# A change to a kernel

A Trainium2 kernel in Tile. Each change is traced through the code before it is run; then its result is given, and at the end why.

## The inputs

The reference program's inputs, by name, type and shape:

~~~text
L0_attn_a_x: float32 [2, 2048, 256]
L0_attn_a_gamma: float32 [256]
L0_attn_a_w_qkva: float32 [768, 256]
L0_attn_b_W_q: float32 [256, 1024]
L0_attn_b_W_k: float32 [256, 1024]
L0_attn_b_W_v: float32 [256, 1024]
L0_attn_b_W_o: float32 [1024, 256]
L0_ffn_W1: float32 [1024, 256]
L0_ffn_b1: float32 [1024]
L0_ffn_W2: float32 [256, 1024]
L0_ffn_b2: float32 [256]
~~~

## The kernel

This version passes the check below. Parts that the changes do not touch are left out, as marked.

~~~python
from contextlib import ExitStack
import concourse.bass as bass
import concourse.tile as tile
from concourse import mybir
from concourse.masks import make_identity, make_upper_triangular
from concourse._compat import with_exitstack
FP = mybir.dt.float32
AF = mybir.ActivationFunctionType
ALU = mybir.AluOpType
AX = mybir.AxisListType
P = 128
B, T, D = 2, 2048, 256
ND = D // P
FF = 4 * D
NF = FF // P
H, DK = 16, 64
NPR = H * DK // P
NCH = B * T // P
CPB = T // P
BC = 4
BT = BC * P
NBLK = T // BT
CH = 64
SQ = 32
NQ = P // SQ
HF, HB, HD, HK = NF // 2, BT // 2, D // 2, H * DK // 2
LN_EPS = 1e-5
RMS_EPS = 1e-12
# ... lines 29 to 44 left out
):
    nc = tc.nc
    xf = x.rearrange("b t d -> (b t) d")
    of = out.rearrange("b t d -> (b t) d")
    const = ctx.enter_context(tc.tile_pool(name="const", bufs=1))
    psum_pool = ctx.enter_context(tc.tile_pool(name="psum", bufs=1, space=bass.MemoryType.PSUM))
    rings = {"ps": list(range(8))}
    def bank(shape, name, tag="ps"):
        ring = rings[tag]
        ring.append(ring.pop(0))
        return psum_pool.tile(shape, FP, tag=f"bank{ring[-1]}", bufs=1, name=name)
    def three_rings():
        order = rings["ps"]
        rings.update(ps=order[:4], uT=order[4:6], oT=order[6:])
    x_sb = const.tile([P, NCH, D], FP, name="x_sb")
    b1_sb = const.tile([P, NF], FP, name="b1_sb")
    b2_sb = const.tile([P, D], FP, name="b2_sb")
    wq = const.tile([P, ND, H * DK], FP, tag="wq", name="wq")
    wk = const.tile([P, ND, H * DK], FP, tag="wk", name="wk")
    wv = const.tile([P, ND, H * DK], FP, tag="wv", name="wv")
    wo = const.tile([P, NPR, D], FP, name="wo")
    ident = const.tile([P, P], FP, name="ident")
    mask2 = const.tile([P, CH], FP, name="mask2")
    mhalf = const.tile([P, BC], FP, name="mhalf")
    wq_t = const.tile([P, 3, HK], FP, tag="wq_t", name="wq_t")
    wk_t = const.tile([P, 3, HK], FP, tag="wk_t", name="wk_t")
    wv_t = const.tile([P, 3, HK], FP, tag="wv_t", name="wv_t")
    norm_pool = ctx.enter_context(tc.tile_pool(name="norm", bufs=2))
    front_ctx = ctx.enter_context(ExitStack())
    early = front_ctx.enter_context(tc.tile_pool(name="early", bufs=1))
    wqkva = early.tile([P, ND, 3 * D], FP, name="wqkva")
    gam = early.tile([P, ND], FP, name="gam")
    w1 = early.tile([P, ND, FF], FP, name="w1")
    w2 = early.tile([P, NF, D], FP, name="w2")
    w1_s = early.tile([P, 3, HF * P], FP, name="w1_s")
    w2_t3 = early.tile([P, 3, HF, HD], FP, name="w2_t3")
    blocks = [b * CPB + k * BC for k in range(NBLK) for b in range(B)]
    def rows(ap, g0, n):
        return ap[g0 * P : (g0 + n) * P, :].rearrange("(c p) d -> p c d", p=P)
# ... lines 84 to 87 left out
    for part in (2, 1, 0):
# ... lines 89 to 95 left out
    for g0 in blocks[3:]:
# ... lines 97 to 100 left out
    mask = early.tile([P, P], FP, name="mask")
# ... lines 102 to 109 left out
    ones = early.tile([P, P], FP, name="ones")
# ... lines 111 to 114 left out
    def chunks(g0, n=BC):
        return list(range(g0, g0 + n))
    def norm_stats(pool, cs, rms=False, bias=False, between=None):
        n, g0 = len(cs), cs[0]
        st = pool.tile([P, BC, 6], FP, tag="st", name=f"st{g0}")
        mv = pool.tile([P, BC, 2], FP, tag="mv", name=f"mv{g0}")
        rs = pool.tile([P, BC], FP, tag="rs", name=f"rs{g0}")
        for c, g in enumerate(cs):
            nc.vector.bn_stats(st[:, c, :], x_sb[:, g, :])
            nc.vector.bn_aggr(mv[:, c, :], st[:, c, :])
            if between and c == n // 2 - 1:
                between()
        mean, var = mv[:, :n, 0], mv[:, :n, 1]
        r = rs[:, :n]
        if rms:
            nc.vector.tensor_scalar(r, var, LN_EPS, RMS_EPS * RMS_EPS / D, ALU.add, ALU.mult)
            nc.vector.tensor_tensor(r, r, var, ALU.max)
        else:
            nc.gpsimd.tensor_scalar_add(r, var, LN_EPS)
        nc.gpsimd.tensor_tensor(r, r, mhalf[:, :n], ALU.pow)
        nb = None
        if bias:
            nb = pool.tile([P, BC], FP, tag="nb", name=f"nb{g0}")
            nc.gpsimd.tensor_tensor(nb[:, :n], mean, r, ALU.mult)
            nc.gpsimd.tensor_scalar_mul(nb[:, :n], nb[:, :n], -1.0)
        return mv, rs, nb
    def norm_rows(pool, cs, stats, xn=None, **kw):
        mv, rs, nb = stats
        if xn is None:
            xn = pool.tile([P, len(cs), D], FP, tag="xn", name=f"xn{cs[0]}", **kw)
        for c, g in enumerate(cs):
            if nb is None:
                nc.vector.tensor_scalar(
                    xn[:, c, :], x_sb[:, g, :], mv[:, c, 0:1], rs[:, c : c + 1],
                    ALU.subtract, ALU.mult,
                )
            else:
# ... lines 152 to 154 left out
                )
        return xn
    def norm_turned(pool, cs, xn, rms=False, xnT=None, **kw):
        n, g0 = len(cs), cs[0]
        if xnT is None:
            xnT = pool.tile([P, ND, n * P], FP, tag="xnT", name=f"xnT{g0}", **kw)
        if not rms and ND * n * P <= 512:
            pt = bank([P, ND, n * P], f"pt{g0}")
            for d in range(ND):
                for c in range(n):
                    nc.tensor.transpose(
                        pt[:, d, c * P : (c + 1) * P], xn[:, c, d * P : (d + 1) * P], ident
                    )
            nc.scalar.copy(xnT, pt)
            return xnT
        xn = xn if isinstance(xn, list) else [xn]
        m = n // len(xn)
        for d in range(ND):
            pt = bank([P, n * P], f"pt{g0}_{d}")
            for c in range(n):
                nc.tensor.transpose(
                    pt[:, c * P : (c + 1) * P], xn[c // m][:, c % m, d * P : (d + 1) * P], ident
                )
            if rms:
                nc.scalar.activation(xnT[:, d, :], pt, AF.Copy, scale=gam[:, d : d + 1])
            else:
                nc.scalar.copy(xnT[:, d, :], pt)
        return xnT
    dram = ctx.enter_context(tc.tile_pool(name="dram", bufs=1, space=bass.MemoryType.DRAM))
    def squares_out(pool, nm, srcs, bufs):
        n = sum(src.shape[2] for src in srcs)
        sq = pool.tile([P, NQ, SQ, n], FP, tag="sq", bufs=bufs, name=f"sq{nm}")
        at = 0
        for src in srcs:
            to = sq[:, :, :, at : at + src.shape[2]].rearrange("p b j q -> p b q j")
            nc.vector.transpose(to, src)
            at += src.shape[2]
        dr = dram.tile([NQ, SQ, NQ, SQ * n], FP, tag=f"dsq{n}", bufs=6, name=f"dsq{nm}")
        nc.sync.dma_start(out=dr.rearrange("a i b c -> (a i) b c"), in_=sq.rearrange("p b j q -> p b (j q)"))
        return dr
    def squares_in(pool, nm, dr, bufs, tag="raw"):
        n = dr.shape[3] // SQ
        raw = pool.tile([P, P, n], FP, tag=tag, bufs=bufs, name=f"raw{nm}")
        for b in range(NQ):
            nc.sync.dma_start(
                out=raw[b * SQ : (b + 1) * SQ].rearrange("i (a j) q -> i a (j q)", a=NQ),
                in_=dr[:, :, b, :].rearrange("a i c -> i a c"),
            )
        return raw
    def norm_squares(pool, cs, xns, bufs, tag="raw", into=None):
        srcs = [xn.rearrange("t c (d b i) -> t b (c d) i", d=ND, b=NQ) for xn in xns]
        dr = squares_out(pool, f"xn{cs[0]}", srcs, bufs)
        return squares_in(pool, f"xn{cs[0]}", dr, into or bufs, tag)
    def norm_end(raw, xnT):
        nc.scalar.copy(
            xnT.rearrange("p d (c t) -> p d c t", t=P), raw.rearrange("p t (c d) -> p d c t", d=ND)
        )
        return xnT
    def ternary_sum(pool, w, name, on_vector):
        wf = w.rearrange("p c e -> p (c e)")
        n = wf.shape[1] // D
        part = pool.tile([P, n], FP, tag="part", name=f"part_{name}")
        if on_vector:
            nc.vector.tensor_reduce(
                part, wf.rearrange("p (a e) -> p a e", e=D), AX.X, ALU.add, apply_absolute_value=True
            )
            return part
        for k in range(n):
            size = pool.tile([P, D], FP, tag="abs", name=f"abs_{name}{k}")
            nc.scalar.activation(size, wf[:, k * D : (k + 1) * D], AF.Abs, accum_out=part[:, k : k + 1])
        return part
    def ternary_total(pool, part, name):
        tot = pool.tile([P, 1], FP, tag="tot", name=f"tot_{name}")
        nc.vector.tensor_reduce(tot, part, AX.X, ALU.add)
        return tot
    def ternary_scale(pool, w, tot, name):
        n = w.shape[1] * w.shape[2]
        pm = bank([P, 1], f"pm_{name}")
        nc.tensor.matmul(pm, lhsT=ones, rhs=tot, start=True, stop=True)
        hs = pool.tile([P, 1], FP, tag="hs", name=f"hs_{name}")
        nc.vector.tensor_scalar(hs, pm, 1.0 / (P * n), 1e-8, ALU.mult, ALU.max)
        nc.vector.tensor_scalar_mul(hs, hs, 0.5)
        nhs = pool.tile([P, 1], FP, tag="nhs", name=f"nhs_{name}")
        nc.vector.tensor_scalar_mul(nhs, hs, -1.0)
        return hs, nhs
    def ternary_part(pool, w, scale, part, name):
        hs, nhs = scale
        n = w.shape[1] * w.shape[2] // 4
        wf = w.rearrange("p c e -> p (c e)")[:, part * n : (part + 1) * n]
        t = pool.tile([P, n], FP, tag="t", name=f"t_{name}{part}")
        nc.vector.scalar_tensor_tensor(t, wf, hs, wf, ALU.is_gt, ALU.subtract)
        nc.vector.scalar_tensor_tensor(t, wf, nhs, t, ALU.is_lt, ALU.subtract)
        nc.gpsimd.tensor_tensor(wf, wf, t, ALU.subtract)
    def scan_part(pool, g0, n, xnT, e, last, between=None):
        nt = n * P
        ps = []
        for part in (2, 1, 0):
            pq = bank([P, BT], f"pq{g0}_{e}_{part}")
            col = part * D + e * P
            for d in range(ND):
                nc.tensor.matmul(
                    pq[:, :nt], lhsT=wqkva[:, d, col : col + P], rhs=xnT[:, d, :],
                    start=(d == 0), stop=(d == ND - 1),
                )
            ps.append(pq[:, :nt])
            if part == 2 and between:
                between()
        pa, pkv, pq = ps
        a = pool.tile([P, BT], FP, tag="a", name=f"a{g0}_{e}")
        nc.scalar.activation(a[:, :nt], pa, AF.Sigmoid)
        sc = pool.tile([P, BT], FP, tag="sc", name=f"sc{g0}_{e}")
        nc.vector.tensor_tensor_scan(sc[:, :nt], a[:, :nt], pkv, last.get(e, 0.0), ALU.mult, ALU.add)
        end = pool.tile([P, 1], FP, tag="end", bufs=6, name=f"end{g0}_{e}")
        nc.gpsimd.tensor_copy(end, sc[:, nt - 1 : nt])
        last[e] = end
        y = pool.tile([P, BT], FP, tag="y", name=f"y{g0}_{e}")
        nc.vector.tensor_tensor(y[:, :nt], sc[:, :nt], pq, ALU.mult)
        return y
    def scan_add(g0, n, ys):
        for e, y in enumerate(ys):
            py = bank([P, BC, P], f"py{g0}_{e}")
            for c in range(n):
                nc.tensor.transpose(py[:, c, :], y[:, c * P : (c + 1) * P], ident)
            xs = x_sb[:, g0 : g0 + n, e * P : (e + 1) * P]
            nc.vector.tensor_tensor(xs, xs, py[:, :n, :], ALU.add)
    def ffn_weights_in():
        lo, hi = slice(0, HF * P), slice(HF * P, FF)
        A11, A12, A21, A22 = w1[:, 0, lo], w1[:, 1, lo], w1[:, 0, hi], w1[:, 1, hi]
        S1, S2, S3, S4 = w1_s[:, 0, :], w1_s[:, 1, :], A21, w1_s[:, 2, :]
        nc.gpsimd.tensor_tensor(S1, A21, A22, ALU.add)
        nc.gpsimd.tensor_tensor(S2, S1, A11, ALU.subtract)
        nc.gpsimd.tensor_tensor(S3, A11, A21, ALU.subtract)
        nc.gpsimd.tensor_tensor(S4, A12, S2, ALU.subtract)
    def ffn_weights_out(first):
        lo, hi = slice(0, HF), slice(HF, NF)
        l, r = slice(0, HD), slice(HD, D)
        B11, B12, B21, B22 = w2[:, lo, l], w2[:, lo, r], w2[:, hi, l], w2[:, hi, r]
        T1, T2, T3, T4 = w2_t3[:, 0], w2_t3[:, 1], B12, w2_t3[:, 2]
        if first:
            nc.gpsimd.tensor_tensor(T1, B12, B11, ALU.subtract)
        else:
            nc.gpsimd.tensor_tensor(T2, B22, T1, ALU.subtract)
            nc.gpsimd.tensor_tensor(T3, B22, B12, ALU.subtract)
            nc.gpsimd.tensor_tensor(T4, B21, T2, ALU.subtract)
    kept = {}
    def ffn_weights_away():
        for nm, w in (("w1", w1), ("w1_s", w1_s), ("w2", w2), ("w2_t3", w2_t3)):
            kept[nm] = dram.tile(w.shape, FP, tag=f"d{nm}", name=f"d{nm}")
            nc.sync.dma_start(out=kept[nm], in_=w)
    def ffn_weights_back(w):
        for nm, t in w.items():
            flat = "p c e -> p (c e)" if len(t.shape) == 3 else "p c f e -> p (c f e)"
            t, k = t.rearrange(flat), kept[nm].rearrange(flat)
            for c in range(0, t.shape[1], 2 * D):
                nc.scalar.dma_start(out=t[:, c : c + 2 * D], in_=k[:, c : c + 2 * D])
                yield
    def weights_kv(w, t):
        l, r = slice(0, HK), slice(HK, H * DK)
        B11, B12, B21, B22 = w[:, 0, l], w[:, 0, r], w[:, 1, l], w[:, 1, r]
        T1, T2, T3, T4 = t[:, 0, :], t[:, 1, :], B12, t[:, 2, :]
        nc.gpsimd.tensor_tensor(T1, B12, B11, ALU.subtract)
        nc.gpsimd.tensor_tensor(T2, B22, T1, ALU.subtract)
        nc.gpsimd.tensor_tensor(T3, B22, B12, ALU.subtract)
        nc.gpsimd.tensor_tensor(T4, B21, T2, ALU.subtract)
    def ffn_rows(pool, g0, xnT, ts=None):
        if ts is None:
            t = pool.tile([P, 4, HB], FP, tag="xT", bufs=1, name=f"xT{g0}")
            ts = [t[:, i, :] for i in range(4)]
        l, r = slice(0, HB), slice(HB, BT)
        B11, B12, B21, B22 = xnT[:, 0, l], xnT[:, 0, r], xnT[:, 1, l], xnT[:, 1, r]
        T1, T2, T3, T4 = ts
        nc.gpsimd.tensor_tensor(T1, B12, B11, ALU.subtract)
        nc.gpsimd.tensor_tensor(T2, B22, T1, ALU.subtract)
        nc.gpsimd.tensor_tensor(T3, B22, B12, ALU.subtract)
        nc.gpsimd.tensor_tensor(T4, B21, T2, ALU.subtract)
        return xnT, ts
    def ffn_in(g0, rhs, hT, tags=("ps", "ps", "ps"), apart=False):
        xnT, (T1, T2, T3, T4) = rhs
        l, r = slice(0, HB), slice(HB, BT)
        lo, hi = slice(0, HF * P), slice(HF * P, FF)
        A11, A12, S3, A22 = w1[:, 0, lo], w1[:, 1, lo], w1[:, 0, hi], w1[:, 1, hi]
        S1, S2, S4 = w1_s[:, 0, :], w1_s[:, 1, :], w1_s[:, 2, :]
        B11, B21, B22 = xnT[:, 0, l], xnT[:, 1, l], xnT[:, 1, r]
        X, Y, Z = {}, {}, {}
        def product(at, a, name, tag, A, Bm):
            new = a not in at
            if new:
                at[a] = bank([P, 2, HB], f"h{name}{g0}_{a}", tag)
            for j in range(2):
                f = 2 * a + j
                nc.tensor.matmul(
                    at[a][:, j, :], lhsT=A[:, f * P : (f + 1) * P], rhs=Bm,
                    start=(new and j == 0), stop=True, skip_group_check=True,
                )
        def C(i, k, a):
            return hT[a + (2 if i == 2 else 0)][:, :, l if k == 1 else r]
        def gelu(i, k, a, src=None):
            for j in range(2):
                f = 2 * a + j + (HF if i == 2 else 0)
                out = C(i, k, a)[:, j, :]
                nc.scalar.activation(
                    out, out if src is None else src[:, j, :], AF.Gelu, bias=b1_sb[:, f : f + 1]
                )
        def p1(a):
            product(X, a, "x", tags[0], A11, B11)
            nc.scalar.copy(C(1, 1, a), X[a])
            if apart:
                nc.vector.tensor_tensor(C(1, 1, a), C(1, 1, a), Y[a], ALU.add)
        def p2(a):
            product(Y, a, "y", tags[1], A12, B21)
            if apart:
                return
            nc.vector.tensor_tensor(C(1, 1, a), C(1, 1, a), Y[a], ALU.add)
            if a == 1:
                gelu(1, 1, 0)
        def p6(a):
            product(X, a, "x", tags[0], S2, T2)
            nc.scalar.copy(C(1, 2, a), X[a])
            if apart:
                gelu(1, 1, a)
            elif a == 0:
                gelu(1, 1, 1)
        def p5(a):
            product(Z, a, "z", tags[2], S1, T1)
            nc.vector.tensor_copy(C(2, 2, a), Z[a])
        def p7(a):
            product(X, a, "x", tags[0], S3, T3)
            nc.vector.tensor_tensor(C(2, 2, a), C(2, 2, a), X[a], ALU.add)
            gelu(2, 2, a)
        def p3(a):
            product(Z, a, "z", tags[2], S4, B22)
            nc.vector.tensor_tensor(C(1, 2, a), C(1, 2, a), Z[a], ALU.add)
            if a == 1 or apart:
                gelu(1, 2, a)
        def p4(a):
            product(X, a, "x", tags[0], A22, T4)
            if a == 0 and not apart:
                gelu(1, 2, a)
            gelu(2, 1, a, X[a])
# ... lines 394 to 400 left out
        for p, a in order:
            p(a)
            yield
    def ffn_out(sums, g0, hT, store=False, tags=("ps", "ps", "ps")):
        l, r = slice(0, HB), slice(HB, BT)
        A11, A12 = [h[:, :, l] for h in hT[:2]], [h[:, :, l] for h in hT[2:]]
        A21, A22 = [h[:, :, r] for h in hT[:2]], [h[:, :, r] for h in hT[2:]]
        cl, cr = slice(0, HD), slice(HD, D)
        lo, hi = slice(0, HF), slice(HF, NF)
        B11, B21, B22, T3 = w2[:, lo, cl], w2[:, hi, cl], w2[:, hi, cr], w2[:, lo, cr]
        T1, T2, T4 = (w2_t3[:, i] for i in range(3))
        banks = {}
        def combine(out, a, b, op):
            for h in range(2):
                nc.vector.tensor_tensor(out[h], a[h], b[h], op)
        def product(name, tag, A, Bm, i, k):
            new = name not in banks
            if new:
                banks[name] = bank([P, 2, HD], f"o{name}{g0}", tag)
            for c in range(2):
                for f in range(HF):
                    nc.tensor.matmul(
                        banks[name][:, c, :], lhsT=A[f // 2][:, f % 2, c * P : (c + 1) * P], rhs=Bm[:, f, :],
                        start=(new and c == 0 and f == 0), stop=(f == HF - 1), skip_group_check=True,
                    )
            g = g0 + 2 * (i - 1)
            xs = x_sb[:, g : g + 2, cl if k == 1 else cr]
            nc.vector.tensor_tensor(xs, xs, banks[name], ALU.add)
        def room():
            t = next(sums)
            return [t[:, :2, :], t[:, 2:, :]]
        S1, S2 = room(), room()
        combine(S1, A21, A22, ALU.add)
        combine(S2, S1, A11, ALU.subtract)
        yield
        product("x", tags[0], A11, B11, 1, 1)
        S3, S4 = room(), room()
        combine(S3, A11, A21, ALU.subtract)
        combine(S4, A12, S2, ALU.subtract)
        yield
        product("z", tags[2], S1, T1, 2, 2)
        yield
        product("x", tags[0], S2, T2, 1, 2)
        yield
        product("y", tags[1], A12, B21, 1, 1)
        yield
        product("x", tags[0], S3, T3, 2, 2)
        yield
        product("z", tags[2], S4, B22, 1, 2)
        if store:
            nc.sync.dma_start(out=rows(of, g0, 2), in_=x_sb[:, g0 : g0 + 2, :])
        yield
        product("x", tags[0], A22, T4, 2, 1)
        if store:
            nc.sync.dma_start(out=rows(of, g0 + 2, 2), in_=x_sb[:, g0 + 2 : g0 + 4, :])
    def hidden_sums(pool, g0):
        t = pool.tile([P, 4, HF, HB], FP, tag="hS", bufs=1, name=f"hS{g0}")
        return (t[:, i] for i in range(4))
    def ffn_bias(g0):
        xs = x_sb[:, g0 : g0 + BC, :]
        nc.gpsimd.tensor_tensor(xs, xs, b2_sb.unsqueeze(1).to_broadcast([P, BC, D]), ALU.add)
    def hidden(pool, g0):
        t = pool.tile([P, NF, BT], FP, tag="hT", bufs=1, name=f"hT{g0}")
        return [t[:, 2 * i : 2 * i + 2, :] for i in range(NF // 2)]
    def run(steps, n=None):
        for _ in steps if n is None else zip(range(n), steps):
            pass
    def front(scan_pool, ffn_pool, tern_pool, then, later):
        last = [{} for _ in range(B)]
        units = [(blocks[0], 2), (blocks[0] + 2, 2)] + [(g0, BC) for g0 in blocks[1:]]
        st, xn, xnT, ys, fst, fn = {}, {}, {}, {}, {}, {}
        def s_(u, bias=True, between=None):
            g0, n = units[u]
            st[u] = norm_stats(scan_pool, chunks(g0, n), rms=True, bias=bias, between=between)
        def r_(u):
            xn[u] = norm_rows(scan_pool, chunks(*units[u]), st.pop(u))
        def t_(u):
            xnT[u] = norm_turned(scan_pool, chunks(*units[u]), xn.pop(u), rms=True)
        def q_(u, e, between=None):
            g0, n = units[u]
            ys.setdefault(u, []).append(scan_part(scan_pool, g0, n, xnT[u], e, last[g0 // CPB], between))
        def a_(u):
            scan_add(*units[u], ys.pop(u))
        def fs_(i):
            fst[i] = norm_stats(ffn_pool, chunks(blocks[i]), bias=True)
        def fr_(i):
            fn[i] = norm_rows(ffn_pool, chunks(blocks[i]), fst.pop(i), bufs=1)
        def ft_(i):
            fn[i] = norm_turned(ffn_pool, chunks(blocks[i]), fn[i], bufs=1)
        def fw_(i):
            fn[i] = ffn_rows(ffn_pool, blocks[i], fn[i])
        def tern(w, scale, part):
            ternary_part(tern_pool, w, scale, part, "w1" if w is w1 else "w2")
        scales = {}
        def quarters_1():
            scales[1] = ternary_scale(tern_pool, w1, tot1, "w1")
            tern(w1, scales[1], 0)
            tern(w1, scales[1], 1)
        def quarters_2():
            scales[2] = ternary_scale(tern_pool, w2, tot2, "w2")
            tern(w2, scales[2], 0)
        s_(0, bias=False)
        r_(0)
        s_(1, bias=False)
        r_(1)
        t_(0)
        q_(0, 0)
        s_(2)
        t_(1)
        q_(0, 1)
        tot1 = ternary_total(tern_pool, ternary_sum(tern_pool, w1, "w1", True), "w1")
        r_(2)
        q_(1, 0)
        s_(3)
        a_(0)
        t_(2)
        q_(1, 1)
        r_(3)
        q_(2, 0, quarters_1)
        sum2 = ternary_sum(tern_pool, w2, "w2", False)
        s_(4)
        a_(1)
        tern(w1, scales[1], 2)
        t_(3)
        q_(2, 1)
        r_(4)
        tern(w1, scales[1], 3)
        ffn_weights_in()
        tot2 = ternary_total(tern_pool, sum2, "w2")
        q_(3, 0)
        fs_(0)
        a_(2)
        t_(4)
        q_(3, 1, quarters_2)
        fr_(0)
        tern(w2, scales[2], 1)
        q_(4, 0)
        fs_(1)
        a_(3)
        tern(w2, scales[2], 2)
        ft_(0)
        q_(4, 1)
        fw_(0)
        tern(w2, scales[2], 3)
        for i in range(len(blocks)):
            u = i + 4
            g0 = blocks[i]
            hT = hidden(ffn_pool, g0)
            if i > 2 and i - 3 < len(later):
                later[i - 3]()
            if i == 2:
                ffn_weights_away()
            steps = ffn_in(g0, fn.pop(i), hT)
            run(steps, 4)
            if i == 0:
                ffn_weights_out(True)
                ffn_weights_out(False)
            elif i + 1 == len(blocks):
                then[0]()
            def middle():
                run(steps, 3)
                if u < len(units):
                    a_(u)
            def outputs():
                run(steps, 2)
                if i + 1 < len(blocks):
                    fr_(i + 1)
                else:
                    then[1]()
                if i > 0 and u + 1 < len(units):
                    r_(u + 1)
                run(steps, 2)
            def rest():
                nonlocal steps
                middle()
                run(steps)
                steps = ffn_out(hidden_sums(ffn_pool, g0), g0, hT)
                outputs()
            if i == 0:
                s_(5, between=rest)
            else:
                rest()
            run(steps, 1)
            if i + 1 < len(blocks):
                ft_(i + 1)
                fw_(i + 1)
                ffn_bias(blocks[i + 1])
                if i == 0:
                    r_(5)
                elif i == 1:
                    ffn_bias(blocks[0])
            else:
                then[2]()
            run(steps, 2)
            if u + 1 < len(units):
                t_(u + 1)
            run(steps)
            if u + 1 < len(units):
                q_(u + 1, 0)
            if i + 2 < len(blocks):
                fs_(i + 2)
            if u + 2 < len(units):
                s_(u + 2)
            if u + 1 < len(units):
                q_(u + 1, 1)
    def attention(keep, pool, state, last):
        halves = [slice(0, CH), slice(CH, P)]
        def feats(h, p):
            return slice(p * P + h * DK, p * P + (h + 1) * DK)
        steps = [(b, n) for n in range(CPB) for b in range(B)]
        d = [dict() for _ in steps]
        before = {}
        act, dve = nc.scalar.copy, nc.vector.tensor_copy
        def pair_sums(n):
            x = pairs[n]
            S = pool.tile([P, 4, P], FP, tag="S", bufs=1, name=f"S{n}")
            l, r = slice(0, P), slice(P, 2 * P)
            x11, x12, x21, x22 = x[:, 0, l], x[:, 1, l], x[:, 0, r], x[:, 1, r]
            for o, a, b_, op in (
                (S[:, 0, :], x21, x22, ALU.add), (S[:, 1, :], S[:, 0, :], x11, ALU.subtract),
                (S[:, 2, :], x11, x21, ALU.subtract), (S[:, 3, :], x12, S[:, 1, :], ALU.subtract),
            ):
                nc.gpsimd.tensor_tensor(o, a, b_, op)
            pairs[n] = x, S
        class Seven:
            def __init__(self, n, nm, tag):
                x, S = pairs[n]
                self.n, self.nm, self.tag = n, nm, tag
                l, r = slice(0, P), slice(P, 2 * P)
                lo, hi = slice(0, HK), slice(HK, 2 * HK)
                w, c = {"qT": (wq, wq_t), "kN": (wk, wk_t), "vN": (wv, wv_t)}[nm]
                self.A = {
                    1: x[:, 0, l], 2: x[:, 1, l], 4: x[:, 1, r],
                    3: S[:, 3, :], 5: S[:, 0, :], 6: S[:, 1, :], 7: S[:, 2, :],
                }
                self.B = {
                    1: w[:, 0, lo], 7: w[:, 0, hi], 2: w[:, 1, lo], 3: w[:, 1, hi],
                    4: c[:, 2, :], 5: c[:, 0, :], 6: c[:, 1, :],
                }
            def take(self):
                shape = [P, NPR, P] if self.nm == "qT" else [P, H * DK]
                bufs = 3 if self.nm == "kN" else 4
                o = [keep.tile(shape, FP, tag=self.nm, bufs=bufs, name=f"{self.nm}{b}_{self.n}") for b in range(B)]
                for b in range(B):
                    d[B * self.n + b][self.nm] = o[b]
                if self.nm == "qT":
                    lo, hi = slice(0, NPR // 2), slice(NPR // 2, NPR)
                    self.C = {11: o[0][:, lo, :], 12: o[0][:, hi, :], 21: o[1][:, lo, :], 22: o[1][:, hi, :]}
                else:
                    lo, hi = slice(0, HK), slice(HK, 2 * HK)
                    self.C = {11: o[0][:, lo], 12: o[0][:, hi], 21: o[1][:, lo], 22: o[1][:, hi]}
            def product(self, at, i, tag=None):
                new = tag is not None
                shape = [P, NPR // 2, P] if self.nm == "qT" else [P, HK]
                if new:
                    setattr(self, at, bank(shape, f"h{self.nm}{self.n}_{at}", tag))
                to = getattr(self, at)
                if self.nm == "qT":
                    for j in range(NPR // 2):
                        nc.tensor.matmul(
                            to[:, j, :], lhsT=self.B[i][:, j * P : (j + 1) * P], rhs=self.A[i],
                            start=(new and j == 0), stop=True, skip_group_check=True,
                        )
                else:
                    nc.tensor.matmul(
                        to, lhsT=self.A[i], rhs=self.B[i], start=new, stop=True, skip_group_check=True
                    )
            def add(self, c, at):
                nc.vector.tensor_tensor(self.C[c], self.C[c], getattr(self, at), ALU.add)
            def go(self, *which):
                for i in which:
                    if i == 2:
                        self.product("Y", 2, "ps")
                    elif i == 1:
                        self.take()
                        self.product("X", 1, self.tag)
                        act(self.C[11], self.X)
                    elif i == 0:
                        self.add(11, "Y")
                    elif i == 5:
                        self.product("Z", 5, self.tag)
                        act(self.C[22], self.Z)
                    elif i == 6:
                        self.product("X", 6)
                        act(self.C[12], self.X)
                    elif i == 7:
                        self.product("X", 7)
                        self.add(22, "X")
                    elif i == 3:
                        self.product("Z", 3)
                        self.add(12, "Z")
                    elif i == 4:
                        self.product("X", 4)
                        act(self.C[21], self.X)
        def turned(src, s, nm, tag):
            b, n = steps[s]
            t = pool.tile([P, NPR, P], FP, tag=tag, bufs=2, name=f"{nm}{b}_{n}")
            for g in range(2):
                pt = bank([P, 4, P], f"h{nm}{b}_{n}_{g}")
                for j in range(4):
                    nc.tensor.transpose(pt[:, j, :], src(4 * g + j), ident)
                nc.vector.tensor_copy(t[:, 4 * g : 4 * g + 4, :], pt)
            d[s][nm] = t
        mask8 = mask2.unsqueeze(1).to_broadcast([P, NPR, CH])
        def products(s, left, nm):
            b, n = steps[s]
            banks = [bank([P, NPR, CH], f"h{nm}{b}_{n}_{h}") for h in range(2)]
            for p in range(NPR):
                for c in range(2):
                    for h in range(2):
                        nc.tensor.matmul(
                            banks[h][halves[c], p, :], lhsT=d[s][left][halves[h], p, halves[c]],
                            rhs=d[s]["qT"][halves[h], p, halves[c]], start=True, stop=True,
                        )
            d[s][nm] = pool.tile([P, 2, NPR, CH], FP, tag=nm, bufs=1, name=f"{nm}{b}_{n}")
            for h in range(2):
                nc.vector.tensor_tensor(d[s][nm][:, h], banks[h], mask8, ALU.mult)
        def inter(s, sums, nm):
            b, n = steps[s]
            banks = [bank([P, NPR, CH], f"h{nm}{b}_{n}_{c}", nm) for c in range(2)]
            for p in range(NPR):
                for c in range(2):
                    if d[s][sums][c] is None:
                        continue
                    for h in range(2):
                        nc.tensor.matmul(
                            banks[c][halves[h ^ c], p, :], lhsT=d[s][sums][c][halves[h], p, :],
                            rhs=d[s]["qT"][halves[h], p, halves[c]],
                            start=(p == 0), stop=False, skip_group_check=True,
                        )
            d[s][nm + "b"] = banks
        def intra(s, sums, nat, pm, nm):
            b, n = steps[s]
            banks = d[s][nm + "b"]
            for p in range(NPR):
                for c in range(2):
                    for h in range(2):
                        nc.tensor.matmul(
                            banks[c][halves[h ^ c], p, :], lhsT=d[s][nat][halves[c], feats(h, p)],
                            rhs=d[s][pm][halves[c], h, p, :],
                            start=(d[s][sums][c] is None and p == 0), stop=True,
                            skip_group_check=True,
                        )
        def evict(s, nm, copy=act):
            b, n = steps[s]
            banks = d[s][nm + "b"]
            t = pool.tile([P, NPR, P], FP, tag=nm, bufs=2 if nm == "uT" else 1, name=f"{nm}{b}_{n}")
            copy(t[:, :, halves[0]], banks[0])
            for h in range(2):
                copy(t[halves[h], :, halves[1]], banks[1][halves[h ^ 1], :, :])
            d[s][nm] = t
        def update(s, left, right, sums):
# ... lines 753 to 764 left out
            for c in range(len(banks)):
                t = state.tile([P, NPR, DK], FP, tag=f"{sums}{b}", bufs=3, name=f"{sums}{b}_{n}_{c}")
# ... lines 767 to 787 left out
        def turn_squares(s, nm, src):
            d[s]["d" + nm] = squares_out(pool, nm + "{}_{}".format(*steps[s]), [src], 2)
        def turn_rows(s, nm):
            d[s]["r" + nm] = squares_in(pool, nm + "{}_{}".format(*steps[s]), d[s]["d" + nm], 2)
        def turn_end(s, nm):
            b, n = steps[s]
            t = pool.tile([P, NPR, P], FP, tag=nm, bufs=1, name=f"{nm}{b}_{n}")
            act(t, d[s]["r" + nm].rearrange("p t q -> p q t"))
            d[s][nm] = t
        def keys_out(s):
            turn_squares(s, "kT", d[s]["kN"].rearrange("t (q b i) -> t b q i", q=NPR, b=NQ))
        def units_out(s):
            turn_squares(s, "uN", d[s]["uT"].rearrange("f q (b i) -> f b q i", b=NQ))
        def units_end(s):
            turn_end(s, "uN")
            d[s]["uN"] = d[s]["uN"].rearrange("p a e -> p (a e)")
        def units(s):
            uT = d[s]["uT"]
            turned(lambda p: uT[:, p, :], s, "uN", "raw")
            d[s]["uN"] = d[s]["uN"].rearrange("p a e -> p (a e)")
        NS = len(steps)
# ... lines 809 to 833 left out
        for s in range(NS):
# ... lines 835 to 955 left out
            if not first and n + 2 < CPB:
                xnT = norm_pool.tile([P, ND, B * P], FP, tag="xnT", bufs=1, name=f"xnT{n + 2}")
# ... lines 958 to 986 left out
    def pair(n):
        return [b * CPB + n for b in range(B)]
    def attention_stats():
        pairs[0] = norm_stats(norm_pool, pair(0), bias=True)
    def attention_rows():
        pairs[0] = norm_rows(norm_pool, pair(0), pairs[0])
    def attention_turned():
        pairs[0] = norm_turned(norm_pool, pair(0), pairs[0], bufs=1)
    class Last:
        g0 = blocks[0]
        def __init__(self, keep, pool):
            self.keep, self.pool = keep, pool
        def room(self, tag, shape, name):
            return self.keep.tile(shape, FP, tag=tag, bufs=3 if tag == "kN" else 4, name=f"{name}{self.g0}")
        def stats(self, g0=None):
            g0 = self.g0 if g0 is None else g0
            self.st = [norm_stats(norm_pool, chunks(g0 + c, 2), bias=True) for c in (0, 2)]
        def rows(self, g0=None):
            g0 = self.g0 if g0 is None else g0
            self.xn = [norm_rows(norm_pool, chunks(g0 + c, 2), st) for c, st in zip((0, 2), self.st)]
        def second_stats(self):
            self.stats(blocks[1])
        def second_rows(self):
            self.rows(blocks[1])
        def second_squares(self):
            self.raw = norm_squares(self.pool, chunks(blocks[1]), self.xn, 2)
        def second_turned(self):
            self.xnT = norm_end(self.raw, self.room("vN", [P, ND, BT], "xnT1_"))
        def turned(self):
            xnT = self.room("qT", [P, ND, BT], "xnT")
            norm_turned(None, chunks(self.g0), self.xn, xnT=xnT)
            ts = const.tile([P, 4, HB], FP, tag="wq_t", name="xT_last")
            self.rhs = ffn_rows(None, self.g0, xnT, [ts[:, i, :] for i in range(4)])
            ffn_bias(self.g0)
        def weights(self, one):
            nonlocal w1, w1_s, w2, w2_t3
            pairs = (("w1", "wk"), ("w1_s", "wk_t")) if one else (("w2", "wv"), ("w2_t3", "wv_t"))
            w = {nm: const.tile(kept[nm].shape, FP, tag=tag, name=f"{nm}_back") for nm, tag in pairs}
            if one:
                w1, w1_s = w.values()
            else:
                w2, w2_t3 = w.values()
            self.parts = ffn_weights_back(w)
        def part(self, n=1):
            if hasattr(self, "parts"):
                run(self.parts, n)
        def begin(self, first):
            if first:
                self.hT = [None] * 4
                self.steps = ffn_in(self.g0, self.rhs, self.hT, ("uT", "ps", "uT"), apart=True)
            for i in range(2):
                at = 2 * i + (0 if first else 1)
                self.hT[at] = self.room("kN" if first else "vN", [P, 2, BT], f"hT{at}_")
        def fill(self, n):
            run(self.steps, n)
        def out(self):
            if not hasattr(self, "outs"):
                sums = (self.room(tag, [P, HF, HB], f"hS{i}_") for i, tag in enumerate(("qT", "qT", "kN", "vN")))
                self.outs = ffn_out(sums, self.g0, self.hT, True, ("uT", "ps", "oT"))
            run(self.outs, 1)
# ... lines 1047 to 1049 left out
    with (
        tc.tile_pool(name="scan", bufs=2) as scan_pool,
        tc.tile_pool(name="ffn1", bufs=2) as ffn_pool,
        tc.tile_pool(name="tern", bufs=2) as tern_pool,
        tc.manual_schedule(engines=by_hand),
    ):
        warm = bank([P, P], "warm")
        for _ in range(12):
            nc.tensor.matmul(warm, lhsT=ones, rhs=ones, start=True, stop=True)
        table = scan_pool.tile([P, 1], FP, tag="table", name="table")
# ... lines 1060 to 1066 left out
    with tc.tile_pool(name="keep", bufs=3) as keep_pool:
        with (
            tc.tile_pool(name="attn", bufs=1) as attn_pool,
            tc.tile_pool(name="state", bufs=1) as state_pool,
# ... lines 1071 to 1074 left out
        with tc.tile_pool(name="ffn2", bufs=1) as ffn_pool, tc.manual_schedule(engines=by_hand):
# ... lines 1076 to 1078 left out
            for i, g0 in enumerate(blocks):
# ... lines 1080 to 1093 left out
                if more:
                    if i > 0:
                        xnT = norm_end(raw, ffn_pool.tile([P, ND, BT], FP, tag="xnT", name=f"xnT{g1}"))
# ... lines 1097 to 1101 left out
def kernel(**inputs):
# ... lines 1103 to 1107 left out
    def given(name):
        return _np.asarray(inputs[name])
# ... lines 1110 to 1124 left out
    for name, a in laid_out.items():
        a = _np.ascontiguousarray(a)
        arrays[f"in_{name}_dram"] = a
        args.append(nc.dram_tensor(f"in_{name}_dram", a.shape, _mybir.dt.from_np(a.dtype), kind="ExternalInput").ap())
    out = nc.dram_tensor("out_0_dram", (B, T, D), _mybir.dt.float32, kind="ExternalOutput").ap()
# ... lines 1130 to 1134 left out
~~~

## The check

Each version is built for the chip and then run in the instruction-level simulator with its race detector on. The run must end, and the outputs must be finite and agree with the reference within bounds. A version can fail by a data race, a semaphore race, a deadlock, NaN or inf, wrong values, a read of memory that it has not written, or a refusal by the build. The simulator fills memory that was never written with NaN and refuses most reads of bytes that still belong to an earlier tile. Tile gives a tile its slot at its first write; tiles of one tag take their slots in the order in which the code first writes them, while other ready work may be reordered; a deadlock over slots is found when the kernel is built.

## Change 1, to the kernel above

~~~diff
--- before.py
+++ after.py
@@ -260,16 +260,80 @@
             if part == 2 and between:
                 between()
         pa, pkv, pq = ps
+        a, kq = scan_room(pool, g0, e)
+        nc.scalar.activation(a[:, :nt], pa, AF.Sigmoid)
+        return scan_rows(pool, g0, e, nt, a, kq, pkv, pq, last)
+    def scan_room(pool, g0, e):
         a = pool.tile([P, BT], FP, tag="a", name=f"a{g0}_{e}")
-        nc.scalar.activation(a[:, :nt], pa, AF.Sigmoid)
-        sc = pool.tile([P, BT], FP, tag="sc", name=f"sc{g0}_{e}")
-        nc.vector.tensor_tensor_scan(sc[:, :nt], a[:, :nt], pkv, last.get(e, 0.0), ALU.mult, ALU.add)
+        return a, pool.tile([P, 2, BT], FP, tag="kq", name=f"kq{g0}_{e}")
+    def scan_rows(pool, g0, e, nt, a, kq, kv, q, last, y=None):
+        sc = kq[:, 0, :nt]
+        y = kq[:, 1, :nt] if y is None else y
+        nc.vector.tensor_tensor_scan(sc, a[:, :nt], kv, last.get(e, 0.0), ALU.mult, ALU.add)
         end = pool.tile([P, 1], FP, tag="end", bufs=6, name=f"end{g0}_{e}")
         nc.gpsimd.tensor_copy(end, sc[:, nt - 1 : nt])
         last[e] = end
-        y = pool.tile([P, BT], FP, tag="y", name=f"y{g0}_{e}")
-        nc.vector.tensor_tensor(y[:, :nt], sc[:, :nt], pq, ALU.mult)
+        nc.vector.tensor_tensor(y, sc, q, ALU.mult)
         return y
+    def scan_weights(room):
+        w = wqkva.rearrange("p d (a e f) -> p d a e f", a=3, e=ND)
+        A11, A12, A21, A22 = w[:, 0, :, 0], w[:, 1, :, 0], w[:, 0, :, 1], w[:, 1, :, 1]
+        S1, S2, S4 = (room[:, i, : 3 * P].rearrange("p (a f) -> p a f", a=3) for i in range(3))
+        nc.gpsimd.tensor_tensor(S1, A21, A22, ALU.add)
+        nc.gpsimd.tensor_tensor(S2, S1, A11, ALU.subtract)
+        nc.gpsimd.tensor_tensor(A21, A11, A21, ALU.subtract)
+        nc.gpsimd.tensor_tensor(S4, A12, S2, ALU.subtract)
+        return {1: A11, 2: A12, 3: S4, 4: A22, 5: S1, 6: S2, 7: A21}
+    def scan_seven(pool, g0, A, rhs, to):
+        xnT, (T1, T2, T3, T4) = rhs
+        l, r = slice(0, HB), slice(HB, BT)
+        Bm = {1: xnT[:, 0, l], 2: xnT[:, 1, l], 3: xnT[:, 1, r], 4: T4, 5: T1, 6: T2, 7: T3}
+        to.extend(scan_room(pool, g0, e) for e in range(ND))
+        a = [t[0].unsqueeze(1) for t in to]
+        kq = [t[1] for t in to]
+        C = {
+            (t, 10 * (e + 1) + h + 1): o[e][:, :, (l, r)[h]]
+            for t, o in (("a", a), ("kq", kq)) for e in range(ND) for h in range(2)
+        }
+        banks = {}
+        def product(t, at, i):
+            new = (t, at) not in banks
+            parts = (2,) if t == "a" else (1, 0)
+            if new:
+                banks[t, at] = bank([P, len(parts), HB], f"q{t}{at}{g0}")
+            for j, part in enumerate(parts):
+                nc.tensor.matmul(
+                    banks[t, at][:, j, :], lhsT=A[i][:, part, :], rhs=Bm[i],
+                    start=(new and j == 0), stop=True, skip_group_check=True,
+                )
+        def add(t, c, at):
+            nc.vector.tensor_tensor(C[t, c], C[t, c], banks[t, at], ALU.add)
+        for t in ("a", "kq"):
+            product(t, "x", 1)
+            nc.scalar.copy(C[t, 11], banks[t, "x"])
+            product(t, "y", 2)
+            add(t, 11, "y")
+        for t in ("a", "kq"):
+            product(t, "x", 6)
+            nc.scalar.copy(C[t, 12], banks[t, "x"])
+            product(t, "z", 5)
+            nc.scalar.copy(C[t, 22], banks[t, "z"])
+        yield
+        product("a", "x", 7)
+        add("a", 22, "x")
+        nc.scalar.activation(C["a", 22], C["a", 22], AF.Sigmoid)
+        product("a", "z", 3)
+        add("a", 12, "z")
+        nc.scalar.activation(a[0], a[0], AF.Sigmoid)
+        product("kq", "x", 7)
+        add("kq", 22, "x")
+        product("a", "x", 4)
+        nc.scalar.activation(C["a", 21], banks["a", "x"], AF.Sigmoid)
+        yield
+        product("kq", "z", 3)
+        add("kq", 12, "z")
+        product("kq", "x", 4)
+        nc.scalar.copy(C["kq", 21], banks["kq", "x"])
     def scan_add(g0, n, ys):
         for e, y in enumerate(ys):
             py = bank([P, BC, P], f"py{g0}_{e}")
@@ -481,6 +545,12 @@
             ys.setdefault(u, []).append(scan_part(scan_pool, g0, n, xnT[u], e, last[g0 // CPB], between))
         def a_(u):
             scan_add(*units[u], ys.pop(u))
+        held = []
+        def y_(u):
+            e = len(ys.setdefault(u, []))
+            a, kq = held[e]
+            g0, n = units[u]
+            ys[u].append(scan_rows(scan_pool, g0, e, n * P, a, kq, kq[:, 0, :], kq[:, 1, :], last[g0 // CPB], wv_t[:, e, :]))
         def fs_(i):
             fst[i] = norm_stats(ffn_pool, chunks(blocks[i]), bias=True)
         def fr_(i):
@@ -546,8 +616,8 @@
             u = i + 4
             g0 = blocks[i]
             hT = hidden(ffn_pool, g0)
-            if i > 2 and i - 3 < len(later):
-                later[i - 3]()
+            if i > 3 and i - 4 < len(later):
+                later[i - 4]()
             if i == 2:
                 ffn_weights_away()
             steps = ffn_in(g0, fn.pop(i), hT)
@@ -555,12 +625,15 @@
             if i == 0:
                 ffn_weights_out(True)
                 ffn_weights_out(False)
+                scan_A = scan_weights(wq_t)
             elif i + 1 == len(blocks):
                 then[0]()
             def middle():
                 run(steps, 3)
-                if u < len(units):
+                if i == 0:
                     a_(u)
+                elif i > 1 and u - 1 < len(units):
+                    a_(u - 1)
             def outputs():
                 run(steps, 2)
                 if i + 1 < len(blocks):
@@ -584,25 +657,39 @@
             if i + 1 < len(blocks):
                 ft_(i + 1)
                 fw_(i + 1)
-                ffn_bias(blocks[i + 1])
                 if i == 0:
                     r_(5)
-                elif i == 1:
-                    ffn_bias(blocks[0])
             else:
                 then[2]()
-            run(steps, 2)
+            scans = i > 0 and u < len(units)
+            if scans:
+                y_(u)
+            run(steps, 1)
+            if scans:
+                y_(u)
+            run(steps, 1)
+            seven = None
             if u + 1 < len(units):
                 t_(u + 1)
+                held.clear()
+                ts = wk_t.rearrange("p a e -> p (a e)")[:, : 4 * HB].rearrange("p (a e) -> p a e", a=4)
+                rhs = ffn_rows(None, None, xnT[u + 1], [ts[:, j, :] for j in range(4)])
+                seven = scan_seven(scan_pool, units[u + 1][0], scan_A, rhs, held)
             run(steps)
-            if u + 1 < len(units):
-                q_(u + 1, 0)
+            if i + 1 < len(blocks):
+                ffn_bias(blocks[i + 1])
+                if i == 1:
+                    ffn_bias(blocks[0])
+            if seven:
+                run(seven, 1)
             if i + 2 < len(blocks):
                 fs_(i + 2)
+            if seven:
+                run(seven, 1)
             if u + 2 < len(units):
-                s_(u + 2)
-            if u + 1 < len(units):
-                q_(u + 1, 1)
+                s_(u + 2, between=lambda: run(seven))
+            if seven:
+                run(seven)
     def attention(keep, pool, state, last):
         halves = [slice(0, CH), slice(CH, P)]
         def feats(h, p):
~~~

### Trace

1. The diff, hunk by hunk.
 - `scan_part` takes `a` and `kq` from `scan_room`. Tag `kq` ([P,2,512], bufs 2) replaces tags `sc` and `y`. `scan_rows` does the scan, the `end` copy and the multiply.
 - `scan_weights` rewrites a quarter of `wqkva` and fills `wq_t`.
 - `scan_seven` forms a seven-product version of the projection in six PSUM banks.
 - `y_` finishes a held unit into `wv_t[:, e, :]`.
 - `later` moves from i>2 to i>3. `scan_weights(wq_t)` runs at i=0.
 - `middle` calls `a_(4)` at i=0, then `a_(u - 1)` from i=2.
 - The tail of the loop calls `y_` twice, builds operands in `wk_t`, moves `ffn_bias` and runs `seven` in pieces.

2. Space and shapes. `sc` and `y` took 2·2 KiB each, 8 KiB together; `kq` takes 2·4 KiB, also 8 KiB, so growth is zero. `wk_t` is 3·512 = 1536 floats flat; `4 * HB` is 1024, which fits. `room[:, i, : 3 * P]` uses 384 of 512. `wv_t[:, e, :]` is 512 wide, equal to n·P for the four-chunk units 5 to 8. A `kq` bank is 2·256 fp32 = 2 KiB, exactly one bank, and an `a` bank is half that.

3. Is the algebra right? The old column is `part * D + e * P`, so "(a e f)" gives a=part, and `w[:, d, :, e]` is block (e,d). Hence A11, A12 = d 0, 1 at e=0, and A21, A22 at e=1. S1=A21+A22, S2=S1−A11, S3=A11−A21, S4=A12−S2. From `ffn_rows`, T1=B12−B11, T2=B22−T1, T3=B22−B12, T4=B21−T2.
 - Bank x holds P1, then P1+P6, +P7, +P4. Bank z holds P5, then P5+P3.
 - C11 = P1+P2. C12 = (P1+P6)+(P5+P3). C22 = P5+(P1+P6+P7). C21 = P1+P6+P7+P4.
 
 Expanding C21: P1+P6+P7 = A11·B11 + S2·T2 + S3·T3 = A21·B11 + A22·T2, and A22·T4 = A22·B21 − A22·T2. The sum is A21·B11+A22·B21, as required. `kq` parts are (1,0), so `kq[:,0]` is the scan operand and `kq[:,1]` the multiplier, as `y_` passes them.

4. Do the sigmoids see complete sums? `C["a", 22]` is activated after x,7 is added. `a[0]` covers C11 and C12; C11 was completed in the first stage and C12 by `add("a", 12, "z")` just above. `C["a", 21]` is taken from the bank after product 4. Each quarter is activated exactly once.

5. PSUM flags. `start=(new and j == 0)`: the second `kq` matmul writes columns 256–511 with `start` off. The Trainium skill's PSUM page says a `first_mm` matmul clears the bits of its whole bank on the written quadrants, so j=1 finds clear bits and overwrites. Later products in the same bank find set bits and add. x and z are separate banks, so no second `first_mm` falls inside an open group. Reads between products are in tile-tracked order.

6. Does the in-place change to `wqkva` spoil a plain reader? After `scan_weights` at i=0, the only users would be `q_` calls. The last is `q_(4, 1)`, before the loop; both loop calls are removed. S1 and S2 read A21 or its sum before `A21` is replaced, and S4 needs only A12 and S2. The output and the second input of that replacement cover identical elements, so it is an elementwise update.

7. Can `kq` with two slots deadlock? `q_(1, 0)` comes before `a_(0)`. The scan for (1,0) is the first write of the third `kq` tile and must wait for the tensor engine's transposes of y(0,0). Those follow the (1,0) matmuls on that queue. By the ring: warm 0, t_(0) 1–2, q(0,0) 3–5, t_(1) 6–7, q(0,1) 0–2, q(1,0) 3–5, py 6 and 7. Bank 6 was emptied by a ScalarE scale in `t_(1)`. Nothing in the chain needs the waiting scan.
 - `q_(2, 0)`: banks 5, pm 6, then 7, 0; `a_(1)` takes 1, 2. Bank 1 was read by ScalarE in `t_(2)`.
 - `q_(3, 0)`: 0–2; `a_(2)` takes 3, 4, emptied by `t_(3)`.
 - `q_(4, 0)`: 3–5; `a_(3)` takes 6, 7, whose last readers are `t_(4)` and a sigmoid.
 
 The wait moved from the multiply to the scan, yet no cycle forms.

8. The loop's slots. At i=0, `a_(4)` in `middle` frees both `kq` tiles before `seven` for unit 5 takes two. At i=1 `y_(5)` runs twice, reading `held[0]` and `held[1]`, before `held.clear()` and unit 6. At i=3 unit 8 is started; with u+2=9 no stats run, and the last `run(seven)` drains it. At i=4 `y_(8)` runs and nothing new begins. `seven` holds six banks, but only `fs_` and `s_`, which take none, run between its stages. `zip(range(n), steps)` stops on the range first, so no stage is lost.

9. Is `x_sb` updated in time? Unit u is block u−1. At i=1 `fs_(3)` needs unit 4, added at i=0. At i=2 `fs_(4)` needs unit 5, and `a_(5)` has run in that `middle`. At i=5 `fs_(7)` needs unit 8, again just added. `fr_(i + 1)` reads rows before the moved `ffn_bias`, and that bias still precedes the next block's `ffn_out`. All stand.

10. In-place scan: `sc` is `kq[:, 0, :nt]` and in `y_` the operand is the same range. Each element is read at the position it is written, and a scan has no mode listed by the Trainium skill's VectorE advanced-details page that splits the pattern over two ports. Both SBUF inputs start at partition 0, so the quadrant hang does not apply. `end` copies the last column before the tile can be released.

11. The borrowed tiles. `wq_t` is last read by `seven` at i=3 and `wk_t` likewise; `wv_t` is written by `y_(8)` at i=4 and read by `a_(8)` in the `middle` of i=5. The shift puts `later[0]` at i=4, `later[1]` at i=5 and `later[2]` at i=6. If `later` prepares q, k, v in that order, `wv_t` is rewritten after its last read; if v came first or second, it would collide. The list, its length and its order are in lines left out. The one-iteration shift matches the end of `wq_t`'s new use. Between `y_(5)` and `y_(6)`, `a_(5)` reads `wv_t` first, in `middle` of i=2.

12. Weighing. No printed line yields a fault. The riskiest new access is the write of y into `wv_t`; it is closed by `a_(u - 1)` in `middle`, ahead of the next `y_`, and by the shifted `i > 3`. The remaining doubt is wrong values if the unseen `later` touches `wv_t` early. The forecast is a pass.

Verdict before the run: it passes the check (chance of passing: 82 in 100).

### Result

The version passed the check. It also gave the right result on a Trainium2 chip.

## Why change 1 passed

A near version deadlocked:

~~~text
DeadlockException: Deadlock detected!
Tile kq24_0_1127 (needed by I-1139, InstTensorCopy from kernel.py::312) is waiting for a slot of tag 'kq' of pool 'scan' (bufs=2); all of that tag's slots are held by kq8_0_854, kq8_1_856.
If the tiles on a line above must be live at the same time, raise bufs= for their tag or give some of them another tag.
  line 1216, in kernel: with _tile.TileContext(nc) as tc:
~~~

From that version to this one:

~~~diff
--- before.py
+++ after.py
@@ -267,6 +267,7 @@
         a = pool.tile([P, BT], FP, tag="a", name=f"a{g0}_{e}")
         return a, pool.tile([P, 2, BT], FP, tag="kq", name=f"kq{g0}_{e}")
-    def scan_rows(pool, g0, e, nt, a, kq, kv, q, last):
-        sc, y = kq[:, 0, :nt], kq[:, 1, :nt]
+    def scan_rows(pool, g0, e, nt, a, kq, kv, q, last, y=None):
+        sc = kq[:, 0, :nt]
+        y = kq[:, 1, :nt] if y is None else y
         nc.vector.tensor_tensor_scan(sc, a[:, :nt], kv, last.get(e, 0.0), ALU.mult, ALU.add)
         end = pool.tile([P, 1], FP, tag="end", bufs=6, name=f"end{g0}_{e}")
@@ -550,5 +551,5 @@
             a, kq = held[e]
             g0, n = units[u]
-            ys[u].append(scan_rows(scan_pool, g0, e, n * P, a, kq, kq[:, 0, :], kq[:, 1, :], last[g0 // CPB]))
+            ys[u].append(scan_rows(scan_pool, g0, e, n * P, a, kq, kq[:, 0, :], kq[:, 1, :], last[g0 // CPB], wv_t[:, e, :]))
         def fs_(i):
             fst[i] = norm_stats(ffn_pool, chunks(blocks[i]), bias=True)
@@ -616,6 +617,6 @@
             g0 = blocks[i]
             hT = hidden(ffn_pool, g0)
-            if i > 2 and i - 3 < len(later):
-                later[i - 3]()
+            if i > 3 and i - 4 < len(later):
+                later[i - 4]()
             if i == 2:
                 ffn_weights_away()
@@ -625,5 +626,5 @@
                 ffn_weights_out(True)
                 ffn_weights_out(False)
-                scan_A = scan_weights(wv_t)
+                scan_A = scan_weights(wq_t)
             elif i + 1 == len(blocks):
                 then[0]()
@@ -672,5 +673,5 @@
                 t_(u + 1)
                 held.clear()
-                ts = wq_t.rearrange("p a e -> p (a e)")[:, : 4 * HB].rearrange("p (a e) -> p a e", a=4)
+                ts = wk_t.rearrange("p a e -> p (a e)")[:, : 4 * HB].rearrange("p (a e) -> p a e", a=4)
                 rhs = ffn_rows(None, None, xnT[u + 1], [ts[:, j, :] for j in range(4)])
                 seven = scan_seven(scan_pool, units[u + 1][0], scan_A, rhs, held)
~~~

The easiest place to break was the life of the two `kq` tiles in the loop. At i=1 `y_(5)` runs twice, then `seven` for unit 6 first writes its own two `kq` tiles. The multiplied rows of unit 5 are read only by `a_(u - 1)` in `middle` at i=2.

In the near version `y` was `kq[:, 1, :nt]`, so `kq8_0` and `kq8_1` (unit 5 starts at chunk 8) stayed live until that later read. The message says exactly this: `kq24_0` (unit 6) waits for tag `kq`, bufs=2, both slots held by those tiles. The waiting InstTensorCopy is likely the first `nc.scalar.copy(C[t, 11], ...)` for "kq". Likely the i=2 work ahead of `a_(5)` in turn sits behind that copy; the pinned engine order is not printed.

Here `y_` passes `wv_t[:, e, :]`, so after the multiply and the `end` copy nothing reads `kq`, and the slots free before `seven` needs them. `wv_t` is available because `scan_weights(wq_t)` no longer takes it, and `i > 3` delays `later`. The rule, a tile needs a free slot of its tag at its first write, comes from the check's text and the message.

The trace in hindsight. Steps 7 and 8 took up the deciding tag but did not finish. Step 7 worked the two-slot question only for the units before the loop, where the transposes do not depend on the waiting scan. Step 8 put `y_(5)` before unit 6's tiles, yet did not say that the `kq` slots are free there only because `y` goes to `wv_t`. Step 12 named that write, but closed the reuse of `wv_t`, not the release of `kq`.

Step 11 rested on left-out lines: the order of `later`. The pass is consistent with `wv_t` being rewritten last. It also settles that the build finds no slot cycle and that the seven products give values within bounds, in the simulator and on the chip.

To carry over. When a split phase keeps its result in a ring tile until a reader in the next iteration, count that tag's slots at the next unit's first write, inside the loop as well as in the lead-in. Where the result moves to a borrowed buffer, check that buffer's next writer too.
